# A change to a kernel

A Trainium2 kernel in raw Bass. Each change is traced through the code before it is run; then its result is given, and at the end why.

## The inputs

The reference program's inputs, by name, type and shape:

~~~text
x: float32 [32, 128, 128]
itok_B_0_2: int32 [32]
itok_B_0_7: int32 [32]
L0_cond_w1_nr: float32 [128, 128]
L0_cond_b1_nr: float32 [128]
L0_cond_w2_nr: float32 [128, 128]
L0_cond_b2_nr: float32 [128]
L0_cond_w1_tsr: float32 [128, 128]
L0_cond_b1_tsr: float32 [128]
L0_cond_w2_tsr: float32 [128, 128]
L0_cond_b2_tsr: float32 [128]
L0_cond_w1_sr: float32 [128, 256]
L0_cond_b1_sr: float32 [256]
L0_cond_w2_sr: float32 [256, 128]
L0_cond_b2_sr: float32 [128]
L0_cond_w3_sr: float32 [128, 128]
L0_cond_b3_sr: float32 [128]
L0_cond_gamma: float32 [128]
L0_cond_beta: float32 [128]
L1_cond_Wi: float32 [8, 128, 512]
L1_cond_bi: float32 [8, 512]
L1_cond_Wo: float32 [8, 512, 128]
L1_cond_bo: float32 [8, 128]
L1_cond_gamma: float32 [8, 128]
L1_cond_beta: float32 [8, 128]
~~~

## The kernel

This version passes the check below.

~~~python
from contextlib import ExitStack
import concourse.bass as bass
from concourse import mybir
P = 128
G = 4
ALU = mybir.AluOpType
ACT = mybir.ActivationFunctionType
F32 = mybir.dt.float32
F32R = mybir.dt.float32r
I32 = mybir.dt.int32
EPS0 = 1e-5
EPS1 = 1e-12
def conditional_then_expert_layers(nc, x, indices, w0, rows0, cols0_dram, wi, wo, b_hid_dram, rows1, out):
    N, S, H = x.shape
    _, E, I = wi.shape
    NG = N // G
    KI = I // P
    BR = 4
    NR, TSR, SR = range(3)
    AHEAD = 3
    assert S == P and H == P and I == 4 * P and NG % 2 == 0 and NG >= 6
    assert w0.shape == (H, 9 * H) and rows0.shape == (5 * H,) and rows1.shape == (3 * E * H,)
    with ExitStack() as ctx:
        def sb(name, shape, dt=F32):
            return ctx.enter_context(nc.sbuf_tensor(name, shape, dt))
        def psum(name, shape):
            return ctx.enter_context(nc.psum_tensor(name, shape, F32))
        def sem(name):
            return ctx.enter_context(nc.semaphore(name))
        ident = sb("ident", [P, P])
        raw_idx = sb("raw_idx", [P, 2, N], I32)
        idx_tmp = sb("idx_tmp", [1, 2, N], I32)
        is_sr = sb("is_sr", [P, N], I32)
        sr_mask = sb("sr_mask", [P, G], I32)
        branch = sb("branch", [1, N + 2 * G], I32)
        expert_of = sb("expert_of", [1, N], I32)
        x_in = sb("x_in", [P, 2, G, H])
        tok = sb("tok", [P, N, H])
        n_tok = sb("n_tok", [P, 2, G, H])
        x1T = sb("x1T", [P, N, S])
        w_in = sb("w_in", [P, 4, H])
        w_first = sb("w_first", [P, 2, G, H])
        w_last = sb("w_last", [P, BR, H])
        w_mid = sb("w_mid", [P, 2, H])
        gb0_row = sb("gb0_row", [P, 2, H])
        cols0 = sb("cols0", [P, 7])
        SR_HI, MID, GAMMA, BETA = range(3, 7)
        b_last = sb("b_last", [2, BR, H])
        b_last_hi = sb("b_last_hi", [2, BR, H], F32R)
        b_last_parts = sb("b_last_parts", [2, BR, H], F32R)
        ones = sb("ones", [2, S], F32R)
        wi_sb = sb("wi_sb", [P, E, I])
        wo_sb = sb("wo_sb", [P, E, KI, H])
        b_hid = sb("b_hid", [P, E, KI])
        w_hid = sb("w_hid", [P, 4, I])
        bo_row = sb("bo_row", [P, E, H])
        g1_row = sb("g1_row", [P, E, H])
        be1_row = sb("be1_row", [P, E, H])
        xT = sb("xT", [P, G, S])
        h_lo = sb("h_lo", [P, 2, G, S])
        h_hi = sb("h_hi", [P, G, S])
        h_sr = sb("h_sr", [P, G, S])
        hidT = sb("hidT", [P, 2, KI, S])
        stats0 = sb("stats0", [P, G, 6])
        mv0 = sb("mv0", [P, 2, G, 2])
        var0 = sb("var0", [P, 2, G])
        rstd0 = sb("rstd0", [P, 2, G])
        stats1 = sb("stats1", [P, 2, 6])
        mv1 = sb("mv1", [P, 2, 2, 2])
        var1 = sb("var1", [P, 2, 2])
        rstd1 = sb("rstd1", [P, 2, 2])
        eps0 = sb("eps0", [P, G])
        eps1 = sb("eps1", [P, 2])
        minus_half = sb("minus_half", [P, G])
        p_xT = psum("p_xT", [P, G, S])
        p_hT = [psum(f"p_hT{k}", [P, G, S]) for k in range(2)]
        p_mid = psum("p_mid", [P, G, S])
        p_last = psum("p_last", [P, G, H])
        p_x1T = psum("p_x1T", [P, G, S])
        p_hid = [psum(f"p_hid{k}", [P, I]) for k in range(2)]
        p_out = (p_mid, p_xT)
        idx_loaded = sem("idx_loaded")
        x_loaded = [sem(f"x_loaded{k}") for k in range(2)]
        tok_start_loaded = sem("tok_start_loaded")
        tok_rest_loaded = sem("tok_rest_loaded")
        w_in_loaded = sem("w_in_loaded")
        cols0_loaded = sem("cols0_loaded")
        b_last_loaded = sem("b_last_loaded")
        b_hid_loaded = sem("b_hid_loaded")
        w0_loaded = sem("w0_loaded")
        wi_loaded = sem("wi_loaded")
        wo_loaded = sem("wo_loaded")
        rows_loaded = sem("rows_loaded")
        zeroed = sem("zeroed")
        ident_made = sem("ident_made")
        idx_step = sem("idx_step")
        idx_ready = sem("idx_ready")
        b_last_step = sem("b_last_step")
        psum_cleared = sem("psum_cleared")
        xT_done = sem("xT_done")
        xT_copied = sem("xT_copied")
        w_first_ready = sem("w_first_ready")
        in_done = sem("in_done")
        h_ready = sem("h_ready")
        mid_done = sem("mid_done")
        sr_ready = sem("sr_ready")
        mask_ready = sem("mask_ready")
        selected = sem("selected")
        last_done = sem("last_done")
        y_ready = sem("y_ready")
        stats0_ready = sem("stats0_ready")
        mv0_ready = sem("mv0_ready")
        var0_ready = sem("var0_ready")
        rstd0_ready = sem("rstd0_ready")
        n_ready = sem("n_ready")
        residual_ready = sem("residual_ready")
        x1T_done = sem("x1T_done")
        x1T_copied = sem("x1T_copied")
        p_x1T_free = sem("p_x1T_free")
        bo_ready = sem("bo_ready")
        biased = sem("biased")
        w_hid_ready = sem("w_hid_ready")
        hid_done = sem("hid_done")
        hidT_ready = sem("hidT_ready")
        o_done = sem("o_done")
        r_ready = sem("r_ready")
        stats1_ready = sem("stats1_ready")
        mv1_ready = sem("mv1_ready")
        var1_ready = sem("var1_ready")
        rstd1_ready = sem("rstd1_ready")
        centred = sem("centred")
        y1_ready = sem("y1_ready")
        stored = sem("stored")
        sp_passed = sem("sp_passed")
        dve_passed = sem("dve_passed")
        x_dram = x.rearrange("(g j) s h -> g s j h", j=G)
        out_dram = out.rearrange("(g j) s h -> g s j h", j=G)
        def wait_alone(eng, s, value, passed):
            eng.wait_ge(s, value)
            eng.sem_inc(passed, 1)
        def group(t, g):
            return t[:, bass.ds(g * G, G), :]
        registers = {}
        def load_values(eng, name, src, first, count, top):
            for k in range(count):
                if f"{name}{k}" not in registers:
                    registers[f"{name}{k}"] = eng.alloc_register(f"{name}{k}")
            regs = [registers[f"{name}{k}"] for k in range(count)]
            eng.load(regs, src[0:1, bass.ds(first, count)])
            return regs, lambda k: eng.snap(regs[k], min_val=0, max_val=top)
        block = ctx.enter_context(nc.Block())
        def row(ap, first, n, parts=P):
            return ap[first:first + n].rearrange("(a n) -> a n", a=1).broadcast_to([parts, n])
        def flat(t):
            return t.rearrange("p a h -> p (a h)")
        W0 = 3 * 16
        ROWS = 3 * 16
        ZEROED = 7
        FIRST, LAST = 3, NG - 2
        @block.sync
        def _(sp):
            def load_x(g, par):
                if g > 1:
                    sp.wait_ge(xT_done, g - 1)
                sp.dma_start(x_in[:, par], x_dram[g]).then_inc(x_loaded[par], 16)
            def token_major(first, count):
                return x[first * G:(first + count) * G].rearrange("n s h -> s n h")
            load_x(0, 0)
            load_x(1, 1)
            sp.dma_start(tok[:, 0:2 * G, :], token_major(0, 2)).then_inc(tok_start_loaded, 16)
            load_x(2, 0)
            load_x(3, 1)
            sp.dma_start(tok[:, 2 * G:N, :], token_major(2, NG - 2)).then_inc(tok_rest_loaded, 16)
            load_x(4, 0)
            load_x(5, 1)
            sp.dma_start(wi_sb[:], wi).then_inc(wi_loaded, 16)
            for g in range(6, NG):
                load_x(g, g % 2)
            sp.dma_start(wo_sb[:], wo).then_inc(wo_loaded, 16)
            for k, t in enumerate((bo_row, g1_row, be1_row)):
                sp.dma_start(flat(t[:]), row(rows1, k * E * H, E * H)).then_inc(rows_loaded, 16)
            with sp.Fori(0, NG - 1) as g:
                wait_alone(sp, y1_ready, g * G + G, sp_passed)
                sp.dma_start(out_dram[bass.ds(g, 1)].rearrange("a s j h -> (a s) j h"),
                             group(tok, g)).then_inc(stored, 16)
            for first in (N - G, N - G + 2):
                sp.wait_ge(y1_ready, first + 2)
                sp.dma_start(out[first:first + 2].rearrange("n s h -> s n h"), tok[:, first:first + 2, :]).then_inc(stored, 16)
            sp.wait_ge(stored, 16 * (NG + 1))
        @block.gpsimd
        def _(pool):
            nc.gpsimd.memset(ident[:], 0.0).then_inc(zeroed, 1)
            pool.wait_ge(zeroed, 1)
            nc.gpsimd.affine_select(out=ident[:], in_=ident[:], compare_op=ALU.not_equal, fill=1.0, base=0,
                                    pattern=[[-1, P]], channel_multiplier=1).then_inc(ident_made, 1)
            nc.gpsimd.memset(ones[:].bitcast(F32), 1.0).then_inc(zeroed, 1)
            nc.gpsimd.memset(b_last[:, 3, :], 0.0).then_inc(zeroed, 1)
            nc.gpsimd.memset(w_last[:, 3, :], 0.0).then_inc(zeroed, 1)
            nc.gpsimd.memset(minus_half[:], -0.5).then_inc(zeroed, 1)
            nc.gpsimd.memset(eps0[:], EPS0).then_inc(zeroed, 1)
            nc.gpsimd.memset(eps1[:], EPS1).then_inc(zeroed, 1)
            pool.wait_ge(zeroed, ZEROED)
            def place_w_first(g, par):
                _, br = load_values(pool, "pool_br", branch, g * G, G, BR - 1)
                if not isinstance(g, int) or g > 1:
                    pool.wait_ge(in_done, g - 1)
                for j in range(G):
                    nc.gpsimd.tensor_copy(w_first[:, par, j:j + 1, :], w_in[:, bass.ds(br(j), 1), :]).then_inc(w_first_ready, 1)
            def invert_deviation0(g, par):
                pool.wait_ge(mv0_ready, g * G + G)
                nc.gpsimd.tensor_tensor(out=var0[:, par, :], in0=mv0[:, par, :, 1], in1=eps0[:], op=ALU.add).then_inc(var0_ready, 1)
                pool.wait_ge(var0_ready, g + 1)
                nc.gpsimd.tensor_tensor(out=rstd0[:, par, :], in0=var0[:, par, :], in1=minus_half[:], op=ALU.pow).then_inc(rstd0_ready, 1)
            def residual(g, par):
                pool.wait_ge(n_ready, g * G + G)
                nc.gpsimd.tensor_tensor(out=group(tok, g), in0=n_tok[:, par],
                                        in1=gb0_row[:, 0:1, :].broadcast_to([P, G, H]), op=ALU.mult).then_inc(residual_ready, 1)
            def add_bo(i, e):
                nc.gpsimd.tensor_tensor(out=tok[:, bass.ds(i, 1), :], in0=tok[:, bass.ds(i, 1), :],
                                        in1=bo_row[:, bass.ds(e, 1), :], op=ALU.add).then_inc(biased, 1)
            def invert_deviation1(u, par):
                if not isinstance(u, int) or u > 1:
                    pool.wait_ge(y1_ready, 2 * u - 2)
                pool.wait_ge(mv1_ready, 2 * u + 2)
                nc.gpsimd.tensor_tensor(out=var1[:, par, :], in0=mv1[:, par, :, 1], in1=eps1[:], op=ALU.add).then_inc(var1_ready, 1)
                pool.wait_ge(var1_ready, u + 1)
                nc.gpsimd.tensor_tensor(out=rstd1[:, par, :], in0=var1[:, par, :], in1=minus_half[:, 0:2], op=ALU.pow).then_inc(rstd1_ready, 1)
            def step(g, par):
                invert_deviation0(g, par)
                if not isinstance(g, int) or g + 3 < NG:
                    place_w_first(g + 3, 1 - par)
                residual(g - 1, 1 - par)
            pool.wait_ge(idx_ready, 1)
            pool.wait_ge(w_in_loaded, 16)
            for g in range(3):
                place_w_first(g, g % 2)
            pool.wait_ge(w0_loaded, W0)
            invert_deviation0(0, 0)
            place_w_first(3, 1)
            invert_deviation0(1, 1)
            place_w_first(4, 0)
            residual(0, 0)
            step(2, 0)
            with pool.Fori(FIRST, LAST, 2) as g:
                step(g, 1)
                step(g + 1, 0)
            step(NG - 1, 1)
            residual(NG - 1, 1)
            pool.wait_ge(rows_loaded, ROWS)
            nc.gpsimd.tensor_tensor(out=bo_row[:], in0=bo_row[:], in1=gb0_row[:, 1:2, :].broadcast_to([P, E, H]),
                                    op=ALU.add).then_inc(bo_ready, 1)
            pool.wait_ge(bo_ready, 1)
            pool.wait_ge(residual_ready, NG)
            def group_step(q, first=False):
                _, ex = load_values(pool, "pool_ex", expert_of, q * G, G, E - 1)
                for j in range(G):
                    add_bo(q * G + j, ex(j))
                    if j % 2 == 1 and not first:
                        invert_deviation1(2 * q - 4 + j // 2, j // 2)
            group_step(0, True)
            group_step(1, True)
            group_step(2)
            with pool.Fori(3, NG) as q:
                group_step(q)
            for u in range(2 * NG - 4, 2 * NG):
                invert_deviation1(u, u % 2)
        @block.tensor
        def _(pe):
            def transpose_x(g, par):
                pe.wait_ge(x_loaded[par], 8 * (g - par) + 16)
                for j in range(G):
                    mm = nc.tensor.transpose(p_xT[:, j, :], x_in[:, par, j, :], ident[:])
                mm.then_inc(xT_done, 1)
            def transpose_n(g, par):
                pe.wait_ge(n_ready, g * G + G)
                pe.wait_ge(p_x1T_free, g + 1)
                for j in range(G):
                    mm = nc.tensor.transpose(p_x1T[:, j, :], n_tok[:, par, j, :], ident[:])
                mm.then_inc(x1T_done, 1)
            def load_branches(g, par):
                return load_values(pe, f"pe_br{par}_", branch, g * G, G, BR - 1)
            def first_product(g, par, after_mid=True):
                pe.wait_ge(w_first_ready, g * G + G)
                pe.wait_ge(xT_copied, g + 1)
                for j in range(G):
                    mm = nc.tensor.matmul(p_hT[0][:, j, :], w_first[:, par, j, :], xT[:, j, :], start=True, stop=True)
                    if j == 0 and after_mid:
                        mm.then_inc(mid_done, 1)
                nc.tensor.matmul(flat(p_hT[1][:]), w_in[:, 3, :], flat(xT[:]), start=True, stop=True).then_inc(in_done, 1)
            def mid_product(g, par, c):
                pe.wait_ge(h_ready, (G + 1) * (g + 1))
                for j in range(G):
                    with pe.If_eq(c[j], SR):
                        nc.tensor.matmul(p_mid[:, j, :], w_mid[:, 0, :], h_lo[:, par, j, :], start=True, stop=False)
                        nc.tensor.matmul(p_mid[:, j, :], w_mid[:, 1, :], h_hi[:, j, :], start=False, stop=True)
            def last_product(g, par, c):
                pe.wait_ge(selected, g + 1)
                if not isinstance(g, int) or g > 0:
                    pe.wait_ge(y_ready, g)
                for j in range(G):
                    slot = bass.ds(pe.snap(c[j], min_val=0, max_val=BR - 1), 1)
                    nc.tensor.matmul(p_last[:, j, :], ones[:], flat(b_last_parts[:, slot, :]), start=True, stop=False)
                    mm = nc.tensor.matmul(p_last[:, j, :], h_lo[:, par, j, :], flat(w_last[:, slot, :]), start=False, stop=True)
                mm.then_inc(last_done, 1)
            def step(g, par, transpose_back=True):
                before = branches[1 - par]
                mid_product(g - 1, 1 - par, before)
                first_product(g, par)
                if not isinstance(g, int) or g < NG - 1:
                    transpose_x(g + 1, 1 - par)
                last_product(g - 1, 1 - par, before)
                if not isinstance(g, int) or g < NG - 1:
                    load_branches(g + 1, 1 - par)
                if transpose_back:
                    transpose_n(g - 3, 1 - par)
            pe.wait_ge(ident_made, 1)
            transpose_x(0, 0)
            pe.wait_ge(idx_ready, 1)
            pe.wait_ge(w_in_loaded, 16)
            branches = [load_branches(g, g)[0] for g in range(2)]
            first_product(0, 0, after_mid=False)
            transpose_x(1, 1)
            pe.wait_ge(w0_loaded, W0)
            pe.wait_ge(psum_cleared, 1)
            pe.wait_ge(b_last_step, 3)
            pe.wait_ge(zeroed, ZEROED)
            step(1, 1, False)
            step(2, 0, False)
            with pe.Fori(FIRST, LAST, 2) as g:
                step(g, 1)
                step(g + 1, 0)
            step(NG - 1, 1)
            def hidden(i, slot, par, after_mid=False):
                pe.wait_ge(w_hid_ready, i + 1)
                for k in range(KI):
                    cols = slice(k * P, (k + 1) * P)
                    mm = nc.tensor.matmul(p_hid[par][:, cols], w_hid[:, slot, cols], flat(x1T[:, bass.ds(i, 1), :]),
                                          start=True, stop=True)
                    if k == 0 and after_mid:
                        mm.then_inc(mid_done, 1)
                mm.then_inc(hid_done, 1)
            def output(i, j, e):
                for k in range(KI):
                    pe.wait_ge(hidT_ready, KI * i + k + 1)
                    mm = nc.tensor.matmul(p_out[j // 2][:, j % 2, :], hidT[:, j % 2, k, :],
                                          wo_sb[:, bass.ds(e, 1), k, :].rearrange("p a h -> p (a h)"),
                                          start=(k == 0), stop=(k == KI - 1))
                mm.then_inc(o_done, 1)
            mid_product(NG - 1, 1, branches[1])
            hidden(0, 0, 0, after_mid=True)
            last_product(NG - 1, 1, branches[1])
            _, e0 = load_values(pe, "pe_e0_", expert_of, 0, G - 1, E - 1)
            pe.wait_ge(wo_loaded, 16)
            def group_step(q, first=False, last=False):
                for j in range(G):
                    i = q * G + j
                    if j == G - 1 and not last:
                        pe.wait_ge(x1T_copied, q + 2)
                    if j < G - 1 or not last:
                        hidden(i + 1, (j + 1) % 4, (j + 1) % 2)
                    if first and j < 3:
                        transpose_n(NG - 3 + j, (NG - 3 + j) % 2)
                    if j % 2 == 0 and not first:
                        pe.wait_ge(r_ready, 2 * q + j // 2 - 1)
                    if j == G - 1:
                        load_values(pe, "pe_ex", expert_of, i, 1 if last else G, E - 1)
                    output(i, j, e0(j) if first and j < G - 1 else pe.snap(registers[f"pe_ex{(j + 1) % G}"], min_val=0, max_val=E - 1))
            group_step(0, first=True)
            with pe.Fori(1, NG - 1) as q:
                group_step(q)
            group_step(NG - 1, last=True)
        @block.scalar
        def _(act):
            act.dma_start(flat(w_in[:]), w0[:, 0:4 * H]).then_inc(w_in_loaded, 16)
            act.dma_start(flat(raw_idx[:]), indices.rearrange("(a b) n -> a (b n)", a=1).broadcast_to([P, 2 * N])).then_inc(idx_loaded, 16)
            act.dma_start(cols0[:], cols0_dram).then_inc(cols0_loaded, 16)
            act.dma_start(flat(w_mid[:]), w0[:, 7 * H:9 * H]).then_inc(w0_loaded, 16)
            act.dma_start(flat(w_last[:, 0:3, :]), w0[:, 4 * H:7 * H]).then_inc(w0_loaded, 16)
            act.dma_start(flat(b_last[:, 0:3, :]), row(rows0, 0, 3 * H, 2)).then_inc(b_last_loaded, 16)
            act.dma_start(flat(gb0_row[:]), row(rows0, 3 * H, 2 * H)).then_inc(w0_loaded, 16)
            act.dma_start(b_hid[:], b_hid_dram).then_inc(b_hid_loaded, 16)
            def copy_xT(g):
                act.wait_ge(xT_done, g + 1)
                nc.scalar.copy(xT[:], p_xT[:]).then_inc(xT_copied, 1)
            def gelu_in(g, par):
                _, br = load_values(act, "act_br", branch, g * G, G, BR - 1)
                act.wait_ge(in_done, g + 1)
                for j in range(G):
                    nc.scalar.activation(h_lo[:, par, j:j + 1, :], p_hT[0][:, j:j + 1, :], ACT.Gelu,
                                         bias=cols0[:, bass.ds(br(j), 1)]).then_inc(h_ready, 1)
                nc.scalar.activation(h_hi[:], p_hT[1][:], ACT.Gelu, bias=cols0[:, SR_HI:SR_HI + 1]).then_inc(h_ready, 1)
            def gelu_mid(g):
                act.wait_ge(mid_done, g + 1)
                nc.scalar.activation(h_sr[:], p_mid[:], ACT.Gelu, bias=cols0[:, MID:MID + 1]).then_inc(sr_ready, 1)
            def copy_x1T(g):
                act.wait_ge(x1T_done, g + 1)
                nc.scalar.activation(group(x1T, g), p_x1T[:], ACT.Identity, bias=cols0[:, BETA:BETA + 1],
                                     scale=cols0[:, GAMMA:GAMMA + 1]).then_inc(x1T_copied, 1)
                act.wait_ge(x1T_copied, g + 1)
                act.sem_inc(p_x1T_free, 1)
            def step(g, par, transpose_back=True):
                gelu_mid(g - 1)
                gelu_in(g, par)
                if not isinstance(g, int) or g < NG - 1:
                    copy_xT(g + 1)
                if transpose_back:
                    copy_x1T(g - 3)
            act.sem_inc(p_x1T_free, 1)
            copy_xT(0)
            act.wait_ge(idx_ready, 1)
            act.wait_ge(cols0_loaded, 16)
            gelu_in(0, 0)
            copy_xT(1)
            step(1, 1, False)
            step(2, 0, False)
            with act.Fori(FIRST, LAST, 2) as g:
                step(g, 1)
                step(g + 1, 0)
            step(NG - 1, 1)
            gelu_mid(NG - 1)
            act.wait_ge(b_hid_loaded, 16)
            def gelu_hidden(i, par, e):
                act.wait_ge(hid_done, i + 1)
                for k in range(KI):
                    nc.scalar.activation(hidT[:, par, k, :], p_hid[par][:, k * P:(k + 1) * P], ACT.Gelu,
                                         bias=b_hid[:, bass.ds(e, 1), k]).then_inc(hidT_ready, 1)
            def group_step(q, first=False):
                _, ex = load_values(act, "act_ex", expert_of, q * G, G, E - 1)
                for j in range(G):
                    gelu_hidden(q * G + j, j % 2, ex(j))
                    if first and j < 3:
                        copy_x1T(NG - 3 + j)
            group_step(0, first=True)
            with act.Fori(1, NG) as q:
                group_step(q)
        @block.vector
        def _(dve):
            dve.wait_ge(idx_loaded, 16)
            nc.vector.tensor_scalar(idx_tmp[:, 0, :], raw_idx[0:1, 0, :], 0, 8, ALU.is_lt, ALU.mult).then_inc(idx_step, 1)
            nc.vector.tensor_scalar(idx_tmp[:, 1, :], raw_idx[0:1, 1, :], 0, E, ALU.is_lt, ALU.mult).then_inc(idx_step, 1)
            nc.vector.tensor_scalar(branch[:, 0:N], raw_idx[0:1, 0, :], 0, 3, ALU.max, ALU.min).then_inc(idx_step, 1)
            dve.wait_ge(idx_step, 3)
            nc.vector.tensor_tensor(branch[:, 0:N], branch[:, 0:N], idx_tmp[:, 0, :], ALU.add).then_inc(idx_step, 1)
            nc.vector.tensor_tensor(expert_of[:], raw_idx[0:1, 1, :], idx_tmp[:, 1, :], ALU.add).then_inc(idx_step, 1)
            nc.vector.memset(branch[:, N:N + 2 * G], 0).then_inc(idx_step, 1)
            dve.wait_ge(idx_step, 6)
            nc.vector.tensor_scalar(branch[:, 0:N], branch[:, 0:N], 3, None, ALU.min).then_inc(idx_step, 1)
            nc.vector.tensor_scalar(expert_of[:], expert_of[:], 0, E - 1, ALU.max, ALU.min).then_inc(idx_step, 1)
            dve.wait_ge(idx_step, 8)
            nc.vector.nop().then_inc(idx_ready, 1)
            nc.vector.tensor_scalar(is_sr[:], raw_idx[:, 0, :], SR, None, ALU.is_equal).then_inc(idx_step, 1)
            nc.vector.memset(p_mid[:], 0.0).then_inc(psum_cleared, 1)
            dve.wait_ge(b_last_loaded, 16)
            dve.wait_ge(zeroed, ZEROED)
            nc.vector.tensor_copy(b_last_hi[:], b_last[:]).then_inc(b_last_step, 1)
            dve.wait_ge(b_last_step, 1)
            nc.vector.tensor_tensor(b_last_parts[:], b_last[:], b_last_hi[:].bitcast(F32), ALU.subtract).then_inc(b_last_step, 1)
            dve.wait_ge(b_last_step, 2)
            nc.vector.tensor_copy(b_last_parts[0:1], b_last_hi[0:1].bitcast(F32)).then_inc(b_last_step, 1)
            def select(g, par):
                if not isinstance(g, int) or g > 0:
                    dve.wait_ge(selected, g)
                nc.vector.tensor_copy(sr_mask[:], is_sr[:, bass.ds(g * G, G)]).then_inc(mask_ready, 1)
                dve.wait_ge(mask_ready, g + 1)
                wait_alone(dve, sr_ready, g + 1, dve_passed)
                nc.vector.copy_predicated(h_lo[:, par], sr_mask[:, :, None].broadcast_to([P, G, S]), h_sr[:]).then_inc(selected, 1)
            def moments0(g, par):
                dve.wait_ge(last_done, g + 1)
                nc.vector.tensor_tensor(group(tok, g), p_last[:], group(tok, g), ALU.add).then_inc(y_ready, 1)
                wait_alone(dve, y_ready, g + 1, dve_passed)
                for j in range(G):
                    nc.vector.bn_stats(stats0[:, j, :], flat(tok[:, bass.ds(g * G + j, 1), :])).then_inc(stats0_ready, 1)
                wait_alone(dve, stats0_ready, g * G + G, dve_passed)
                for j in range(G):
                    nc.vector.bn_aggr(mv0[:, par, j, :], stats0[:, j, :]).then_inc(mv0_ready, 1)
            def norm0(g, par, reuse=True):
                dve.wait_ge(rstd0_ready, g + 1)
                if reuse:
                    dve.wait_ge(x1T_done, g - 1)
                    dve.wait_ge(residual_ready, g - 1)
                for j in range(G):
                    nc.vector.tensor_scalar(n_tok[:, par, j:j + 1, :], tok[:, bass.ds(g * G + j, 1), :],
                                            mv0[:, par, j, 0:1], rstd0[:, par, j:j + 1],
                                            ALU.subtract, ALU.mult).then_inc(n_ready, 1)
            def place_w_hid(i, slot, e):
                if not isinstance(i, int) or i > 3:
                    dve.wait_ge(hid_done, i - 3)
                nc.vector.tensor_copy(w_hid[:, slot:slot + 1, :], wi_sb[:, bass.ds(e, 1), :]).then_inc(w_hid_ready, 1)
            dve.wait_ge(idx_step, 9)
            dve.wait_ge(tok_start_loaded, 16)
            select(0, 0)
            moments0(0, 0)
            select(1, 1)
            moments0(1, 1)
            norm0(0, 0, False)
            dve.wait_ge(tok_rest_loaded, 16)
            select(2, 0)
            moments0(2, 0)
            norm0(1, 1, False)
            with dve.Fori(FIRST, LAST, 2) as g:
                select(g, 1)
                moments0(g, 1)
                norm0(g - 1, 0)
                select(g + 1, 0)
                moments0(g + 1, 0)
                norm0(g, 1)
            _, ex = load_values(dve, "dve_e0_", expert_of, 0, AHEAD, E - 1)
            dve.wait_ge(wi_loaded, 16)
            for k in range(AHEAD):
                place_w_hid(k, k, ex(k))
            select(NG - 1, 1)
            moments0(NG - 1, 1)
            norm0(NG - 2, 0)
            def moments1(u, par):
                pair = tok[:, bass.ds(u * 2, 2), :]
                dve.wait_ge(o_done, 2 * u + 2)
                dve.wait_ge(biased, 2 * u + 2)
                nc.vector.tensor_tensor(pair, p_out[par][:, 0:2, :], pair, ALU.add).then_inc(r_ready, 1)
                wait_alone(dve, r_ready, u + 1, dve_passed)
                for j in range(2):
                    nc.vector.bn_stats(stats1[:, j, :], flat(tok[:, bass.ds(2 * u + j, 1), :])).then_inc(stats1_ready, 1)
                wait_alone(dve, stats1_ready, 2 * u + 2, dve_passed)
                for j in range(2):
                    nc.vector.bn_aggr(mv1[:, par, j, :], stats1[:, j, :]).then_inc(mv1_ready, 1)
            def result(u, par, e):
                for j in range(2):
                    rj = tok[:, bass.ds(2 * u + j, 1), :]
                    nc.vector.scalar_tensor_tensor(out=rj, in0=rj, scalar=mv1[:, par, j, 0:1],
                                                   in1=g1_row[:, bass.ds(e[j], 1), :],
                                                   op0=ALU.subtract, op1=ALU.mult).then_inc(centred, 1)
                dve.wait_ge(rstd1_ready, u + 1)
                dve.wait_ge(centred, 2 * u + 2)
                for j in range(2):
                    rj = tok[:, bass.ds(2 * u + j, 1), :]
                    nc.vector.scalar_tensor_tensor(out=rj, in0=rj, scalar=rstd1[:, par, j:j + 1],
                                                   in1=be1_row[:, bass.ds(e[j], 1), :],
                                                   op0=ALU.mult, op1=ALU.add).then_inc(y1_ready, 1)
            def group_step(q, first=False, last=False):
                low = 0 if first else G
                n = low + (AHEAD + 1 if last else AHEAD + G)
                _, ex = load_values(dve, "dve_ex", expert_of, q * G - low, n, E - 1)
                e = {k - low: ex(k) for k in range(n) if k < low or k >= low + AHEAD}
                place_w_hid(q * G + AHEAD, 3, e[3])
                if first:
                    norm0(NG - 1, 1)
                    dve.wait_ge(rows_loaded, ROWS)
                else:
                    moments1(2 * q - 1, 1)
                if not last:
                    place_w_hid(q * G + AHEAD + 1, 0, e[4])
                if not first:
                    result(2 * q - 2, 0, (e[-4], e[-3]))
                if not last:
                    place_w_hid(q * G + AHEAD + 2, 1, e[5])
                moments1(2 * q, 0)
                if not last:
                    place_w_hid(q * G + AHEAD + 3, 2, e[6])
                if not first:
                    result(2 * q - 1, 1, (e[-2], e[-1]))
            group_step(0, first=True)
            with dve.Fori(1, NG - 1) as q:
                group_step(q)
            group_step(NG - 1, last=True)
            _, ex = load_values(dve, "dve_ex", expert_of, N - G, G, E - 1)
            e = [ex(k) for k in range(G)]
            result(2 * NG - 2, 0, e[0:2])
            moments1(2 * NG - 1, 1)
            dve.wait_ge(mv1_ready, N)
            result(2 * NG - 1, 1, e[2:4])
def kernel(**inputs):
    import numpy as _np
    import concourse.bacc as _bacc
    from concourse import mybir as _mybir
    from concourse.bass_utils import run_bass_kernel_spmd as _run
    a0 = {k[len("L0_cond_"):]: _np.asarray(v) for k, v in inputs.items() if k.startswith("L0_cond_")}
    a1 = {k[len("L1_cond_"):]: _np.asarray(v) for k, v in inputs.items() if k.startswith("L1_cond_")}
    h = a0["w1_nr"].shape[0]
    laid_out = {
        "x": _np.asarray(inputs["x"]),
        "indices": _np.stack([_np.asarray(inputs["itok_B_0_2"]), _np.asarray(inputs["itok_B_0_7"])]),
        "w0": _np.concatenate([a0["w1_nr"], a0["w1_tsr"], a0["w1_sr"], a0["w2_nr"], a0["w2_tsr"], a0["w3_sr"],
                               a0["w2_sr"][:h], a0["w2_sr"][h:]], axis=1),
        "rows0": _np.concatenate([a0["b2_nr"], a0["b2_tsr"], a0["b3_sr"], a0["gamma"], a0["beta"]]),
        "cols0": _np.stack([a0["b1_nr"], a0["b1_tsr"], a0["b1_sr"][:h], a0["b1_sr"][h:], a0["b2_sr"],
                            a0["gamma"], a0["beta"]], axis=1),
        "wi": a1["Wi"].transpose(1, 0, 2),
        "wo": a1["Wo"].reshape(a1["Wo"].shape[0], -1, h, h).transpose(2, 0, 1, 3),
        "b_hid": a1["bi"].reshape(-1, a1["bi"].shape[1] // h, h).transpose(2, 0, 1),
        "rows1": _np.concatenate([a1["bo"].ravel(), a1["gamma"].ravel(), a1["beta"].ravel()]),
    }
    nc = _bacc.Bacc("TRN2", target_bir_lowering=False, num_devices=1)
    arrays, args = {}, []
    for name, a in laid_out.items():
        a = _np.ascontiguousarray(a)
        arrays[f"in_{name}_dram"] = a
        args.append(nc.dram_tensor(f"in_{name}_dram", a.shape, _mybir.dt.from_np(a.dtype), kind="ExternalInput").ap())
    args.append(nc.dram_tensor("out_0_dram", laid_out["x"].shape, _mybir.dt.float32, kind="ExternalOutput").ap())
    conditional_then_expert_layers(nc, *args)
    r = _run(nc, [arrays], core_ids=[0])
    return r.results[0]["out_0_dram"]
~~~

## The check

Each version is built for the chip and then run in the instruction-level simulator with its race detector on. The run must end, and the outputs must be finite and agree with the reference within bounds. A version can fail by a data race, a semaphore race, a deadlock, NaN or inf, wrong values, a read of memory that it has not written, or a refusal by the build. The simulator fills memory that was never written with NaN and refuses most reads of bytes that still belong to an earlier tile.

## Change 1, to the kernel above

~~~diff
--- before.py
+++ after.py
@@ -200,12 +200,6 @@
             nc.gpsimd.memset(eps0[:], EPS0).then_inc(zeroed, 1)
             nc.gpsimd.memset(eps1[:], EPS1).then_inc(zeroed, 1)
             pool.wait_ge(zeroed, ZEROED)
-            def place_w_first(g, par):
-                _, br = load_values(pool, "pool_br", branch, g * G, G, BR - 1)
-                if not isinstance(g, int) or g > 1:
-                    pool.wait_ge(in_done, g - 1)
-                for j in range(G):
-                    nc.gpsimd.tensor_copy(w_first[:, par, j:j + 1, :], w_in[:, bass.ds(br(j), 1), :]).then_inc(w_first_ready, 1)
             def invert_deviation0(g, par):
                 pool.wait_ge(mv0_ready, g * G + G)
                 nc.gpsimd.tensor_tensor(out=var0[:, par, :], in0=mv0[:, par, :, 1], in1=eps0[:], op=ALU.add).then_inc(var0_ready, 1)
@@ -227,18 +221,10 @@
                 nc.gpsimd.tensor_tensor(out=rstd1[:, par, :], in0=var1[:, par, :], in1=minus_half[:, 0:2], op=ALU.pow).then_inc(rstd1_ready, 1)
             def step(g, par):
                 invert_deviation0(g, par)
-                if not isinstance(g, int) or g + 3 < NG:
-                    place_w_first(g + 3, 1 - par)
                 residual(g - 1, 1 - par)
-            pool.wait_ge(idx_ready, 1)
-            pool.wait_ge(w_in_loaded, 16)
-            for g in range(3):
-                place_w_first(g, g % 2)
             pool.wait_ge(w0_loaded, W0)
             invert_deviation0(0, 0)
-            place_w_first(3, 1)
             invert_deviation0(1, 1)
-            place_w_first(4, 0)
             residual(0, 0)
             step(2, 0)
             with pool.Fori(FIRST, LAST, 2) as g:
@@ -271,11 +257,13 @@
                 for j in range(G):
                     mm = nc.tensor.transpose(p_xT[:, j, :], x_in[:, par, j, :], ident[:])
                 mm.then_inc(xT_done, 1)
-            def transpose_n(g, par):
+            def transpose_n(g, par, after_mid=False):
                 pe.wait_ge(n_ready, g * G + G)
                 pe.wait_ge(p_x1T_free, g + 1)
                 for j in range(G):
                     mm = nc.tensor.transpose(p_x1T[:, j, :], n_tok[:, par, j, :], ident[:])
+                    if j == 0 and after_mid:
+                        mm.then_inc(mid_done, 1)
                 mm.then_inc(x1T_done, 1)
             def load_branches(g, par):
                 return load_values(pe, f"pe_br{par}_", branch, g * G, G, BR - 1)
@@ -330,14 +318,12 @@
                 step(g, 1)
                 step(g + 1, 0)
             step(NG - 1, 1)
-            def hidden(i, slot, par, after_mid=False):
+            def hidden(i, slot, par):
                 pe.wait_ge(w_hid_ready, i + 1)
                 for k in range(KI):
                     cols = slice(k * P, (k + 1) * P)
                     mm = nc.tensor.matmul(p_hid[par][:, cols], w_hid[:, slot, cols], flat(x1T[:, bass.ds(i, 1), :]),
                                           start=True, stop=True)
-                    if k == 0 and after_mid:
-                        mm.then_inc(mid_done, 1)
                 mm.then_inc(hid_done, 1)
             def output(i, j, e):
                 for k in range(KI):
@@ -347,7 +333,8 @@
                                           start=(k == 0), stop=(k == KI - 1))
                 mm.then_inc(o_done, 1)
             mid_product(NG - 1, 1, branches[1])
-            hidden(0, 0, 0, after_mid=True)
+            transpose_n(NG - 3, 1, after_mid=True)
+            hidden(0, 0, 0)
             last_product(NG - 1, 1, branches[1])
             _, e0 = load_values(pe, "pe_e0_", expert_of, 0, G - 1, E - 1)
             pe.wait_ge(wo_loaded, 16)
@@ -358,8 +345,8 @@
                         pe.wait_ge(x1T_copied, q + 2)
                     if j < G - 1 or not last:
                         hidden(i + 1, (j + 1) % 4, (j + 1) % 2)
-                    if first and j < 3:
-                        transpose_n(NG - 3 + j, (NG - 3 + j) % 2)
+                    if first and j < 2:
+                        transpose_n(NG - 2 + j, j)
                     if j % 2 == 0 and not first:
                         pe.wait_ge(r_ready, 2 * q + j // 2 - 1)
                     if j == G - 1:
@@ -416,8 +403,13 @@
             with act.Fori(FIRST, LAST, 2) as g:
                 step(g, 1)
                 step(g + 1, 0)
+            _, ex = load_values(act, "act_e0_", expert_of, 0, AHEAD, E - 1)
+            act.wait_ge(wi_loaded, 16)
+            for i in range(AHEAD):
+                nc.scalar.copy(w_hid[:, i:i + 1, :], wi_sb[:, bass.ds(ex(i), 1), :]).then_inc(w_hid_ready, 1)
             step(NG - 1, 1)
             gelu_mid(NG - 1)
+            copy_x1T(NG - 3)
             act.wait_ge(b_hid_loaded, 16)
             def gelu_hidden(i, par, e):
                 act.wait_ge(hid_done, i + 1)
@@ -428,8 +420,8 @@
                 _, ex = load_values(act, "act_ex", expert_of, q * G, G, E - 1)
                 for j in range(G):
                     gelu_hidden(q * G + j, j % 2, ex(j))
-                    if first and j < 3:
-                        copy_x1T(NG - 3 + j)
+                    if first and j < 2:
+                        copy_x1T(NG - 2 + j)
             group_step(0, first=True)
             with act.Fori(1, NG) as q:
                 group_step(q)
@@ -450,6 +442,16 @@
             nc.vector.nop().then_inc(idx_ready, 1)
             nc.vector.tensor_scalar(is_sr[:], raw_idx[:, 0, :], SR, None, ALU.is_equal).then_inc(idx_step, 1)
             nc.vector.memset(p_mid[:], 0.0).then_inc(psum_cleared, 1)
+            def place_w_first(g, par):
+                _, br = load_values(dve, "dve_br", branch, g * G, G, BR - 1)
+                if not isinstance(g, int) or g > 1:
+                    dve.wait_ge(in_done, g - 1)
+                for j in range(G):
+                    nc.vector.tensor_copy(w_first[:, par, j:j + 1, :], w_in[:, bass.ds(br(j), 1), :]).then_inc(w_first_ready, 1)
+            dve.wait_ge(idx_step, 9)
+            dve.wait_ge(w_in_loaded, 16)
+            place_w_first(0, 0)
+            place_w_first(1, 1)
             dve.wait_ge(b_last_loaded, 16)
             dve.wait_ge(zeroed, ZEROED)
             nc.vector.tensor_copy(b_last_hi[:], b_last[:]).then_inc(b_last_step, 1)
@@ -482,35 +484,26 @@
                     nc.vector.tensor_scalar(n_tok[:, par, j:j + 1, :], tok[:, bass.ds(g * G + j, 1), :],
                                             mv0[:, par, j, 0:1], rstd0[:, par, j:j + 1],
                                             ALU.subtract, ALU.mult).then_inc(n_ready, 1)
+            def step(g, par):
+                moments0(g, par)
+                select(g + 1, 1 - par)
+                norm0(g, par, reuse=not isinstance(g, int) or g > 1)
+                place_w_first(g + 3, 1 - par)
             def place_w_hid(i, slot, e):
                 if not isinstance(i, int) or i > 3:
                     dve.wait_ge(hid_done, i - 3)
                 nc.vector.tensor_copy(w_hid[:, slot:slot + 1, :], wi_sb[:, bass.ds(e, 1), :]).then_inc(w_hid_ready, 1)
-            dve.wait_ge(idx_step, 9)
+            place_w_first(2, 0)
+            select(0, 0)
             dve.wait_ge(tok_start_loaded, 16)
-            select(0, 0)
-            moments0(0, 0)
-            select(1, 1)
-            moments0(1, 1)
-            norm0(0, 0, False)
-            dve.wait_ge(tok_rest_loaded, 16)
-            select(2, 0)
-            moments0(2, 0)
-            norm0(1, 1, False)
+            for g in range(FIRST):
+                if g == 2:
+                    dve.wait_ge(tok_rest_loaded, 16)
+                step(g, g % 2)
             with dve.Fori(FIRST, LAST, 2) as g:
-                select(g, 1)
-                moments0(g, 1)
-                norm0(g - 1, 0)
-                select(g + 1, 0)
-                moments0(g + 1, 0)
-                norm0(g, 1)
-            _, ex = load_values(dve, "dve_e0_", expert_of, 0, AHEAD, E - 1)
-            dve.wait_ge(wi_loaded, 16)
-            for k in range(AHEAD):
-                place_w_hid(k, k, ex(k))
-            select(NG - 1, 1)
+                step(g, 1)
+                step(g + 1, 0)
             moments0(NG - 1, 1)
-            norm0(NG - 2, 0)
             def moments1(u, par):
                 pair = tok[:, bass.ds(u * 2, 2), :]
                 dve.wait_ge(o_done, 2 * u + 2)
@@ -540,6 +533,9 @@
                 n = low + (AHEAD + 1 if last else AHEAD + G)
                 _, ex = load_values(dve, "dve_ex", expert_of, q * G - low, n, E - 1)
                 e = {k - low: ex(k) for k in range(n) if k < low or k >= low + AHEAD}
+                if first:
+                    dve.wait_ge(w_hid_ready, AHEAD)
+                    dve.wait_ge(wi_loaded, 16)
                 place_w_hid(q * G + AHEAD, 3, e[3])
                 if first:
                     norm0(NG - 1, 1)
~~~

### Trace

1. Hunks in order.
   - Pool loses `place_w_first`, its calls, and the waits on `idx_ready`, `w_in_loaded` and `in_done`.
   - PE `transpose_n` gains `after_mid` (`mid_done`), and `hidden` loses it. `transpose_n(NG - 3, 1, after_mid=True)` now stands before `hidden(0, 0, 0)`. The first group transposes only NG-2 and NG-1 (`p_x1T`, `x1T_done`).
   - ACT copies `w_hid` slots 0..2 from `wi_sb` using new registers `act_e0_`, moves `copy_x1T(NG - 3)` up, and keeps two copies in its first group.
   - DVE gains `place_w_first` (`w_first`, `w_in`, `branch`, `w_first_ready`) and a new `step`: moments0(g), select(g+1), norm0(g), place_w_first(g+3). It drops the first three `place_w_hid` calls and waits on `w_hid_ready` and `wi_loaded` in its first group.

2. Pool without `idx_ready`: does it still read anything DVE computed? It loads `expert_of` in `group_step`. Before that it passes `pool.wait_ge(mv0_ready, g * G + G)`. DVE increments `mv0_ready` only after `dve.wait_ge(idx_step, 8)`, so `expert_of` has landed. Pool no longer reads `w_in` or `branch`. `gb0_row` is still covered by `w0_loaded`, and the constants by `zeroed`.

3. Operands of the first placements. DVE waits `idx_step` 9, which includes the final clamp of `branch`, and `w_in_loaded` 16. The copy is SBUF to SBUF with shape [P,1,H] on both sides, and `br` is at most 3 against four `w_in` slots. Calls 0 and 1 need no reuse wait. Call 2 waits `in_done` 1, which is first_product(0); that needs `w_first_ready` 4, `xT_copied` 1 and `w_in_loaded`. None of those needs a later DVE instruction. `psum_cleared` and all three `b_last_step` increments come before call 2, so PE step(1) is not blocked by it.

4. `w_first` slots. Step(0) places 3 in slot 1 after `in_done` 2, i.e. after first_product(1) has read it. Step(1) places 4 in slot 0 after `in_done` 3, and step(2) places 5 in slot 1 after 4. In general, step(g) places g+3 after `in_done` g+2, when first_product(g+1) is done with that slot. PE waits `w_first_ready` 4(g+1), incremented by DVE alone.

5. Does the loop run past the end? `Fori(3, NG-2, 2)` ends with g = NG-3 and then g+1 = NG-2, so placements NG and NG+1 occur. They load `branch` from N to N+2G-1. The buffer is `[1, N + 2 * G]` and its tail is memset to 0 before `idx_step` 6. Placement NG+1 waits `in_done` NG, from first_product(NG-1), which needs placement NG-1 made in step(NG-4). The excess copies overwrite slots already consumed, and the bounds hold.

6. Could select before norm0 deadlock? In step(g), moments0(g) waits `last_done` g+1. PE reaches last_product(g) in its step(g+1), which needs `selected` g+1 (DVE step(g-1)), `y_ready` g, and placement g+1 (DVE step(g-2)). Then select(g+1) waits `sr_ready` g+2, hence `mid_done` g+2 from first_product(g+2). That needs placement g+2, made in step(g-1), and PE must first finish step(g+1) with transpose_n(g-2), needing norm0(g-2). All are earlier on DVE.
   Numbers for g=0: select(1) needs first_product(2), placement 2 is made, and `xT_copied` 3 comes from ACT step(1).
   For g=2: select(3) needs first_product(4), placement 4 comes from step(1), and transpose_n(0) has `n_ready` 4.
   For g=3: select(4) needs first_product(5), placement 5 comes from step(2), and transpose_n(1) has `n_ready` 8. No cycle in these trips.

7. norm0(g) in the same step waits `rstd0_ready` g+1. Pool's order is invert 0, invert 1, residual 0, invert 2, residual 1, and so on. Invert(1) needs moments0(1), which follows norm0(0), whose only pool need is invert(0). Residual(g-1) follows invert(g) and needs norm0(g-1), already issued. For g=2, `n_tok[:,0]` is reused after `x1T_done` 1 and `residual_ready` 1; PE supplies the former in step(3) after last_product(2), with `selected` 3 from DVE step(1). For g of 0 or 1, `g > 1` is false and both halves are fresh. `mv0` reaches norm0 through the pool's wait on `mv0_ready`. `rstd0` and `var0` reuse by invert(g) follows residual(g-2), which waited `n_ready`.

8. Other reuse under the new order. `sr_mask` is guarded by `selected` g. `h_sr` is overwritten by gelu_mid(g) only after `mid_done` g+1, behind last_product(g-1), which waited `selected` g. `h_lo[par]` is overwritten by gelu_in(g) after `in_done` g+1, behind last_product(g-2). `p_last` is guarded by `y_ready`. `tok` groups 0 and 1 are covered by `tok_start_loaded`, and moments0(2) by the wait at `g == 2`.

9. The last `mid_done`. Increments come from first_product(1..NG-1), giving NG-1, plus the new transpose giving NG. The skill page on TensorE states that matmuls start and complete in program order, so its completion covers mid_product(NG-1). Could that transpose stall? It waits `n_ready` 4(NG-2), from norm0(NG-3), before select(NG-1) in DVE order. It waits `p_x1T_free` NG-2: one initial increment plus copies 0..NG-4, the last in ACT step(NG-1), ahead of gelu_mid(NG-1). ACT's copy there needs only transpose_n(NG-4). Both are met, and parity 1 matches odd NG-3.

10. Remaining transposes: j=0 gives NG-2 in half 0, and j=1 gives NG-1 in half 1. ACT copies NG-3 before gelu_hidden(0), then NG-2 after it and NG-1 after gelu_hidden(1). PE at j=0 issues hidden(1), transpose NG-2 (`p_x1T_free` NG-1), then output(0). At j=1, transpose NG-1 needs `p_x1T_free` NG and `n_ready` 4·NG. DVE supplies the latter after moments0(NG-1), whose last_product PE issued earlier, and after `x1T_done` NG-2, already supplied. ACT's copy total is NG-3+1+2 = NG, matching `x1T_copied` q+2 at q=NG-2.

11. `w_hid` with two writers. ACT has waited `idx_ready` and `wi_loaded`; SP issues `wi` after `xT_done` 4, long available. Copies 0..2 raise `w_hid_ready` to 3. DVE waits `w_hid_ready` 3 before placing slot 3, so waits of 1..3 are met only by ACT and 4 onward only by DVE. Slot 0 is rewritten by DVE after `hid_done` 1, and also after ACT's write. hidden(0) reads `x1T` token 0, which PE knows through `p_x1T_free`, incremented after ACT's `x1T_copied` wait.

12. PSUM: no allocation changed. output(0) writes `p_mid` after `hidT_ready` 1, behind ACT's gelu_mid(NG-1). The new transpose uses the `p_x1T` bank after ACT has released it. No DVE access to either bank overlaps.

13. Registers: DVE names go from 3+11 to 4+11, which equals PE's 8+3+4 = 15. ACT has 4+4+3 = 11. The Trainium skill does not say how many exist, so a small build risk stays open.

14. Weighing: no race, cycle or unwritten read was found. The riskiest new access is ACT's write of `w_hid` slots that DVE later rewrites, closed by `dve.wait_ge(w_hid_ready, AHEAD)` with the `hid_done` waits. Next is the displaced `mid_done`, closed by PE order. Register pressure on DVE is the residual doubt. The forecast is a pass.

Verdict before the run: it passes the check (chance of passing: 87 in 100).

### Result

The version passed the check.

## Why change 1 passed

A near version deadlocked:

~~~text
DeadlockException: Deadlock detected!
simulate(): machine quiescent with 27 timeline(s) still parked — deadlock:
  core 0 I-183: parked on SemWait { wait: SyncWait { sync_type: semaphore, id: 131, ant_name: Some("mv0_ready"), wait_mode: sem_ge_imm, wait_value: Some(32), wait_reg: None }, receive_overhead_ns: 35 }
  core 0 I-1917: parked on SemWait { wait: SyncWait { sync_type: semaphore, id: 124, ant_name: Some("mid_done"), wait_mode: sem_ge_imm, wait_value: Some(8), wait_reg: None }, receive_overhead_ns: 8 }
[cut]
~~~

From that version to this one (the hunks that bear on the fault; 3 others are left out):

~~~diff
--- before.py
+++ after.py
@@ -258,9 +258,11 @@
                     mm = nc.tensor.transpose(p_xT[:, j, :], x_in[:, par, j, :], ident[:])
                 mm.then_inc(xT_done, 1)
-            def transpose_n(g, par):
+            def transpose_n(g, par, after_mid=False):
                 pe.wait_ge(n_ready, g * G + G)
                 pe.wait_ge(p_x1T_free, g + 1)
                 for j in range(G):
                     mm = nc.tensor.transpose(p_x1T[:, j, :], n_tok[:, par, j, :], ident[:])
+                    if j == 0 and after_mid:
+                        mm.then_inc(mid_done, 1)
                 mm.then_inc(x1T_done, 1)
             def load_branches(g, par):
@@ -317,5 +319,5 @@
                 step(g + 1, 0)
             step(NG - 1, 1)
-            def hidden(i, slot, par, after_mid=False):
+            def hidden(i, slot, par):
                 pe.wait_ge(w_hid_ready, i + 1)
                 for k in range(KI):
@@ -323,6 +325,4 @@
                     mm = nc.tensor.matmul(p_hid[par][:, cols], w_hid[:, slot, cols], flat(x1T[:, bass.ds(i, 1), :]),
                                           start=True, stop=True)
-                    if k == 0 and after_mid:
-                        mm.then_inc(mid_done, 1)
                 mm.then_inc(hid_done, 1)
             def output(i, j, e):
@@ -334,5 +334,6 @@
                 mm.then_inc(o_done, 1)
             mid_product(NG - 1, 1, branches[1])
-            hidden(0, 0, 0, after_mid=True)
+            transpose_n(NG - 3, 1, after_mid=True)
+            hidden(0, 0, 0)
             last_product(NG - 1, 1, branches[1])
             _, e0 = load_values(pe, "pe_e0_", expert_of, 0, G - 1, E - 1)
@@ -403,6 +404,11 @@
                 step(g, 1)
                 step(g + 1, 0)
+            _, ex = load_values(act, "act_e0_", expert_of, 0, AHEAD, E - 1)
+            act.wait_ge(wi_loaded, 16)
+            for i in range(AHEAD):
+                nc.scalar.copy(w_hid[:, i:i + 1, :], wi_sb[:, bass.ds(ex(i), 1), :]).then_inc(w_hid_ready, 1)
             step(NG - 1, 1)
             gelu_mid(NG - 1)
+            copy_x1T(NG - 3)
             act.wait_ge(b_hid_loaded, 16)
             def gelu_hidden(i, par, e):
@@ -498,8 +504,4 @@
                 step(g, 1)
                 step(g + 1, 0)
-            _, ex = load_values(dve, "dve_e0_", expert_of, 0, AHEAD, E - 1)
-            dve.wait_ge(wi_loaded, 16)
-            for k in range(AHEAD):
-                place_w_hid(k, k, ex(k))
             moments0(NG - 1, 1)
             def moments1(u, par):
~~~

The weak spot is the last group's `mid_done`, which no `first_product` supplies. DVE's `step(NG-2)` runs `select(NG-1)`. That needs `sr_ready` NG, so ACT's `gelu_mid(NG-1)` needs `mid_done` NG.

In the near version that increment came from `hidden(0, 0, 0, after_mid=True)`, behind `pe.wait_ge(w_hid_ready, i + 1)`. DVE placed the first `w_hid` only after its loop, behind that same select. This closes a cycle DVE, ACT, PE, DVE. The message agrees: `mid_done` is parked at 8, which is NG, and `mv0_ready` at 32, which is G·NG. So `moments0(NG-1)` never finished. The message does not print PE's or DVE's own wait; the code gives them.

Here `transpose_n(NG - 3, 1, after_mid=True)` carries the increment. It needs `n_ready` 4(NG-2) = 24 from `norm0(NG-3)`, earlier on DVE than the select. Its `p_x1T_free` NG-2 = 6 is met by ACT's `step(NG-1)`, before `gelu_mid(NG-1)`. ACT also fills slots 0 to 2 before `step(NG-1)`. By the code either alteration alone would open the cycle (not run).

The original kernel ran `place_w_hid(k, k, ex(k))` before `select(NG-1, 1)`. The deciding rule comes from the code: no engine may wait on an increment that depends on its own later instruction.

On a chip. No chip run of this version is shown, and a pass in the simulator leaves that open.

The trace in hindsight. The forecast was right. Step 9 decided it: it counts `mid_done` to NG-1 from the products plus one from the transpose, and shows `n_ready` 4(NG-2) and `p_x1T_free` NG-2 met beforehand. Step 11 shows `w_hid` filled by ACT without DVE. Step 6's general source, `first_product(g+2)`, ends at g = NG-3; step 9 supplies the last trip. The build's acceptance settles step 13's doubt about registers for this build. Steps 2 to 12 rest on printed lines, and step 9 also on the TensorE skill page's order of matmuls.

To carry over. When an engine's work is reordered around a loop, trace the last trip separately: find which instruction supplies the increment that the loop body no longer supplies, and check that none of its waits needs a later instruction of the waiting engine.
